# A change to a kernel

A Trainium2 kernel in raw Bass. Each change is traced through the code before it is run; then its result is given, and at the end why.

## The inputs

From the reference program:

~~~python
kernel_name = 'mk_macaron_d1_jaxref_r8_bceeae'
_drawn_inputs = setup_inputs
def setup_inputs(seed: int=0):
    np.random.seed(seed)
    _w = jnp.asarray
    def _L0_attn_setup():
        import jax, jax.numpy as jnp
        import numpy as np
        B, S, E, H = (2, 256, 128, 16)
        D = E // H
        key = jax.random.key(seed)
        ks = jax.random.split(key, 5)
        return {'hidden_states': jax.random.normal(ks[0], (B, S, E), dtype=jnp.float32), 'c_attn_w': jax.random.normal(ks[1], (E, 3 * E), dtype=jnp.float32) * 0.02, 'c_attn_b': jax.random.normal(ks[2], (3 * E,), dtype=jnp.float32) * 0.02, 'c_proj_w': jax.random.normal(ks[3], (E, E), dtype=jnp.float32) * 0.02, 'c_proj_b': jax.random.normal(ks[4], (E,), dtype=jnp.float32) * 0.02}
    _L0_attn_in = _L0_attn_setup()
    def _L0_ffn_setup():
        import jax, jax.numpy as jnp
        import numpy as np
        H, I, E_ROUTED, TOP_K = (128, 352, 7, 2)
        B, S = (4, 256)
        def _expert(h, g, u, d):
            return jnp.einsum('...i,hi->...h', jax.nn.silu(h @ g.T) * (h @ u.T), d)
        key = jax.random.key(seed)
        ks = jax.random.split(key, 10)
        sc = 0.02
        return {'x': jax.random.normal(ks[0], (B, S, H), dtype=jnp.float32), 'sg': jax.random.normal(ks[1], (I, H), dtype=jnp.float32) * sc, 'su': jax.random.normal(ks[2], (I, H), dtype=jnp.float32) * sc, 'sd': jax.random.normal(ks[3], (H, I), dtype=jnp.float32) * sc, 'rg': jax.random.normal(ks[4], (E_ROUTED, I, H), dtype=jnp.float32) * sc, 'ru': jax.random.normal(ks[5], (E_ROUTED, I, H), dtype=jnp.float32) * sc, 'rd': jax.random.normal(ks[6], (E_ROUTED, H, I), dtype=jnp.float32) * sc, 'wr': jax.random.normal(ks[7], (E_ROUTED, H), dtype=jnp.float32) * sc, 'rb': jnp.zeros((E_ROUTED,), dtype=jnp.float32)}
    _L0_ffn_in = _L0_ffn_setup()
    _d = {'L0_attn_hidden_states': _L0_attn_in['hidden_states'], 'L0_attn_c_attn_w': _L0_attn_in['c_attn_w'], 'L0_attn_c_attn_b': _L0_attn_in['c_attn_b'], 'L0_attn_c_proj_w': _L0_attn_in['c_proj_w'], 'L0_attn_c_proj_b': _L0_attn_in['c_proj_b'], 'L0_ffn_sg': _L0_ffn_in['sg'], 'L0_ffn_su': _L0_ffn_in['su'], 'L0_ffn_sd': _L0_ffn_in['sd'], 'L0_ffn_rg': _L0_ffn_in['rg'], 'L0_ffn_ru': _L0_ffn_in['ru'], 'L0_ffn_rd': _L0_ffn_in['rd'], 'L0_ffn_wr': _L0_ffn_in['wr'], 'L0_ffn_rb': _L0_ffn_in['rb']}
    _x0 = _d['L0_attn_hidden_states']
    _d['L0_attn_hidden_states'] = jax.random.normal(jax.random.fold_in(jax.random.key(seed), 1), (2, 1024, 128), dtype=_x0.dtype)
    del _x0
    return _d
def setup_inputs(seed=0):
    import zlib
    import numpy as np
    out = dict(_drawn_inputs(seed))
    spreads = {'L0_ffn_rb': (0.0, 0.8)}
    factors = {'L0_attn_c_attn_w': 8.0,
     'L0_attn_c_attn_b': 8.0,
     'L0_attn_c_proj_w': 8.0,
     'L0_attn_c_proj_b': 2.77,
     'L0_ffn_sg': 5.527,
     'L0_ffn_su': 5.253,
     'L0_ffn_sd': 5.278,
     'L0_ffn_rg': 8.0,
     'L0_ffn_ru': 8.0,
     'L0_ffn_rd': 8.0,
     'L0_ffn_wr': 8.0}
    for name, (base, spread) in spreads.items():
        noise = np.random.default_rng([zlib.crc32(name.encode()), seed]).standard_normal(out[name].shape)
        drawn = base * np.exp(spread * noise) if base else spread * noise
        out[name] = jnp.asarray(drawn.astype(out[name].dtype))
    for name, factor in factors.items():
        out[name] = (out[name] * factor).astype(out[name].dtype)
    return out
~~~

## The kernel

This version passes the check below. Parts that the changes do not touch are left out, as marked.

~~~python
from contextlib import ExitStack
import numpy as np
import concourse.bass as bass
from concourse import mybir
F32 = mybir.dt.float32
F32R = mybir.dt.float32r
BF16 = mybir.dt.bfloat16
ALU = mybir.AluOpType
ACT = mybir.ActivationFunctionType
AX = mybir.AxisListType
P = 128
BATCH, SEQ, EMB = 2, 1024, 128
HEADS, HDIM = 16, 8
TOKENS = BATCH * SEQ
TT = TOKENS // P
CHUNK = 512
NCH = TOKENS // CHUNK
TPC = CHUNK // P
HID, ROUTED = 352, 7
# ... lines 20 to 23 left out
GROUPS = BATCH * HEADS // 4
GPB = GROUPS // BATCH
KT = SEQ // P
NGATE = 8
def at(start, n):
    return slice(start, start + n) if isinstance(start, int) else bass.ds(start, n)
HT = [(0, P), (P, P), (2 * P, HID - 2 * P)]
GH, GL, UH, UL, DN = 0, HID, 2 * HID, 3 * HID, 4 * HID
WCOLS = 4 * HID + 3 * 2 * EMB
ACOLS = 3 * P
NJ = (2 * TOKENS + ROUTED * (P - 1)) // P
SPAN = 2 * TT
# ... lines 36 to 47 left out
assert sum(n for _, n in BATCHES) == NJ and {WHOLE, FIRST} <= {j for j, _ in BATCHES}
BATCH_OF = [b for b, (_, n) in enumerate(BATCHES) for _ in range(n)]
BEFORE = (13, 11)
JOBS = [[("s", t) for t in range(b)] + [("r", j) for j in range(NJ)] + [("s", t) for t in range(b, TT)]
        for b in BEFORE]
NQ = NJ + TT
def shared_done(f, c):
    return max(q + 1 for q, (kind, t) in enumerate(JOBS[f]) if kind == "s" and t // TPC == c)
# ... lines 56 to 58 left out
ONE_AT_AGAIN = (43, NQ)
ONE_UP = (45, NQ)
def at_bank(f, q):
    return AT_BANKS[q % 2 if ONE_AT[f] <= q < ONE_AT_AGAIN[f] else 0]
def up_bank(f, q):
    return q % 2 if q < ONE_UP[f] else 0
def batch_at(f, step):
    for b, (j, _) in enumerate(BATCHES):
# ... lines 67 to 75 left out
def maxima():
    runs = []
    for i in range(KT):
# ... lines 79 to 84 left out
MAXES = maxima()
NMAX = len(MAXES)
PER_HEAD = 3
UNITS = [(kt, half, tuple(range(j, j + per)))
         for kt in range(KT) for half in range(2) if kt < 4 * (half + 1)
         for per in [min(4, CHUNK // (CHUNK * (half + 1) - max(kt * P, CHUNK * half)))]
         for per in [(1, 1, 2, 2, 4)[per]]
         for j in range(0, 4, per)]
NU = len(UNITS)
FIRST_UNIT = [min(n for n, (kt, _, _) in enumerate(UNITS) if kt == k) for k in range(KT)] + [NU]
DIAGONAL_UNITS = [sum(1 for kt, half, _ in UNITS if kt == k and half == k // 4) for k in range(KT)]
# ... lines 96 to 107 left out
                [("max", 1, n) for n in range(1, LEAD)]
LOOPED = GROUPS - 2
LOOP3 = LOOPED // 3
LOOP, LAST_BUT_ONE, LAST = 0, 1, 2
# ... lines 112 to 118 stand in the diff
RING_END = RING0[LAST] + RINGN * (GROUPS - 1) + len(RINGS[LAST])
def count(p, u, each, more):
    return p * (3 * each) + (u * each + more)
def loads(p, u, d):
    return p + ((u + d) // 3 + 1)
G_BANK, U_BANK, Y_BANK, Z_BANK, R_BANK = (0, 2), (1, 3), 4, 6, 7
AT_BANKS = (5, 7)
N_BANKS = (5, 4)
RING, SLOTS, O_BANK = (2, 7, 3), (0, 1, 4), (5, 6)
# ... lines 128 to 132 left out
RING_LAST = RING0[LAST] + RINGN * (GROUPS - 1)
EARLY_BANKS = [RING[((GROUPS - 1) % 3 * RINGN + RING0[LAST] + k) % 3] for k in range(3)]
# ... lines 135 to 137 left out
R_BANKS = [[R_BANK, R_BANK], [EARLY_BANKS[0], R_BANK]]
# ... lines 139 to 148 left out
def place_memory(K, ctx):
# ... lines 150 to 153 left out
    K.z_dram = [K.nc.dram_tensor(f"z_rows{f}", (SORTED, ROW), F32, kind="Internal").ap() for f in range(2)]
    K.y_dram = [K.nc.dram_tensor(f"y_rows{f}", (SPARES + 2 * TOKENS, EMB), F32, kind="Internal").ap() for f in range(2)]
    K.q_dram = K.nc.dram_tensor("q_stack", (GROUPS * 4, 32, SEQ), F32, kind="Internal").ap()
    K.k_dram = K.nc.dram_tensor("k_stack", (GROUPS * 4, 32, SEQ), F32, kind="Internal").ap()
    K.out_tiles = K.result.rearrange("b (t p) e -> p (b t) e", p=P)
    K.x = sb("x", [P, TT, EMB])
    K.wall = sb("wall", [P, EXPERTS * WCOLS], F32R)
    K.small = {}
    for w in ("q", "k", "v", "p"):
        for part in ("h", "l"):
            K.small[w + part] = sb(f"w{w}_{part}", [P, EMB], F32R)
    K.rw = sb("rw", [P, 2 * NGATE], F32R)
    K.ident = sb("ident", [P, P])
    K.ident_b = sb("ident_b", [P, P], BF16)
    K.mask_b = sb("mask_b", [P, P], BF16)
    K.b_q = sb("b_q", [P, 1])
    K.b_k = sb("b_k", [P, 1])
    K.b_v = sb("b_v", [P, EMB])
    K.b_p = sb("b_p", [P, EMB])
    K.rb_row = sb("rb_row", [P, NGATE])
    K.rank = sb("rank", [P, NGATE])
    K.rank_i = sb("rank_i", [P, NGATE], mybir.dt.int32)
    K.lane_i = sb("lane_i", [P, 1], mybir.dt.int32)
    K.lane = sb("lane", [P, 1])
    K.stats = sb("stats", [P, 2, TPC, 6])
    K.mv = sb("mv", [P, 2, TPC, 2])
    K.var_e = sb("var_e", [P, 2, TPC])
    K.half_neg = sb("half_neg", [P, TPC])
    K.rstd = sb("rstd", [P, 2, TPC])
    K.m_neg = sb("m_neg", [P, 2, TPC])
    K.mr_neg = sb("mr_neg", [P, 2, TPC])
    K.z0 = sb("z0", [P, TPC, EMB])
    K.before_b = sb("before_b", [P, P], BF16)
    K.ones_b = sb("ones_b", [P, P], BF16)
    K.tile0 = sb("tile0", [P, NJ])
    K.ids = sb("ids", [P, TT])
    K.again = sb("again", [P, NGATE, TT])
    K.zero = sb("zero", [P, ROW])
    K.w = sb("w", [P, 2, TT])
    K.region = sb("region", [P, NGATE])
    K.spare = sb("spare", [P, NJ])
    K.rows_at = sb("rows_at", [P, NJ], mybir.dt.int32)
    K.d_run = sb("d_run", [P, NGATE * TT])
    K.d_cnt = sb("d_cnt", [P, N_CNT, NGATE])
    K.d_used = sb("d_used", [P, 1 + NGATE])
    K.pad_at = sb("pad_at", [P, ROUTED], mybir.dt.int32)
    K.to_row = sb("to_row", [P, NJ], mybir.dt.int32)
    K.slots = sb("slots", [P, SPAN], mybir.dt.int32)
    K.e_row = sb("e_row", [P, NJ])
    K.id_row = sb("id_row", [P, NJ])
    K.w_at = sb("w_at", [P, NJ], mybir.dt.int32)
    with ExitStack() as s:
        zt = [sb(f"zt_{part}", [P, TOKENS], F32R, scope=s) for part in ("h", "l")]
        with ExitStack() as s2:
            K.silu = sb("silu", [P, 2, HID], scope=s2)
# ... lines 209 to 225 left out
            with ExitStack() as s3:
                K.nat = {w: sb(f"nat_{w}", [P, EXPERTS, 3, EMB], scope=s3) for w in ("g", "u")}
                K.nat["d"] = sb("nat_d", [P, EXPERTS * HID + 32], scope=s3)
# ... lines 229 to 267 left out
        K.zrow[1] = sb("zrow_late", [P, TT, ROW], scope=s)
    zrows = [[rows[:, c * TPC:(c + 1) * TPC, 0:EMB] for c in range(NCH)] for rows in K.zrow]
    K.z = [zrows[0], [K.z0[:, :, :], z1[:, :, :]] * 2, zrows[1]]
# ... lines 271 to 273 left out
    K.yc = [(yc0, yc1)[c // 2][:, c % 2] for c in range(NCH)]
    with ExitStack() as s:
        K.o_all = sb("o_all", [P, GROUPS + 1, KT, 32], scope=s)
        K.probs = sb("probs", [P, 2, 4, SEQ], scope=s)
        K.vg = sb("vg", [P, KT, 4, 32], scope=s)
        K.queries = [None, None, sb("queries2", [P, SEQ], F32R, scope=s)]
        K.ot = sb("ot", [P, 2, CHUNK], scope=s)
        K.queries[0] = sb("queries0", [P, SEQ], F32R, scope=s)
        K.v_all = sb("v_all", [P, GROUPS, KT, 32], scope=s)
        K.queries[1] = sb("queries1", [P, SEQ], F32R, scope=s)
        K.rsum = sb("rsum", [P, 16, 1], scope=s)
        K.mxp = sb("mxp", [P, 4, KT, PER_HEAD], scope=s)
        K.nmax = sb("nmax", [P, 4, KT], scope=s)
        K.mm_hl = sb("mm_hl", [P, 4, 2, KT], F32R, scope=s)
        K.m_rows = sb("m_rows", [64, P], F32R, scope=s)
    K.psum = ctx.enter_context(K.nc.psum_tensor("psum", [P, 8, CHUNK], F32))
    K.ld = {n: sem(f"ld_{n}") for n in ("nat", "nat2", "small", "bias", "const", "out")}
    K.ld_x = [sem(f"ld_x{b}") for b in range(BATCH)]
    K.passed = sem("passed")
    K.consts = sem("consts")
    K.tp_pe, K.tp_hi, K.tp_lo = sem("tp_pe"), sem("tp_hi"), sem("tp_lo")
    K.sw_hi, K.sw_lo = sem("sw_hi"), sem("sw_lo")
    K.padded, K.blank, K.cleared, K.padded0 = sem("padded"), sem("blank"), sem("cleared"), sem("act_padded")
    K.NS = [{n: sem(f"n{k}_{n}") for n in
                  ("bn", "mv", "rstd", "z", "tr", "hi", "lo")} for k in range(3)]
    K.RS = {n: sem(f"r_{n}") for n in ROUTE_STEPS}
    K.FF = [{n: sem(f"f{k}_{n}") for n in
                 ("up", "silu", "act", "tr", "hi", "lo", "down", "yev", "ids", "zt", "zhi", "zlo", "mix", "weighted")} for k in range(2)]
    K.z_sc = [sem(f"z_sc{h}") for h in range(2)]
    K.spares, K.given = sem("spares"), sem("given")
    K.numbered, K.rows_known = sem("numbered"), sem("rows_known")
    K.blank_rows = [sem(f"blank_rows{f}") for f in range(2)]
    K.z_ld = [sem(f"z_ld{b}") for b in range(len(BATCHES))]
    K.y_st = [sem(f"y_st{v}") for v in range(RING_Y)]
    K.y_ld = [sem(f"y_ld{c}") for c in range(NCH)]
    K.consts2 = sem("consts2")
    K.rested, K.rests = sem("rested"), 0
    K.A = {n: sem(f"a_{n}") for n in
            ("q1", "q1f", "q1h", "q1l", "q", "qf", "qh", "ql", "v", "vev", "vb", "init",
             "ring", "taken", "mm", "sp", "ex", "mk", "pv", "oev", "vg", "ready", "nm", "rs", "vi", "og", "otr", "oh", "ol", "op", "bp", "xup")}
    K.q_st = [sem(f"q_st{c}") for c in range(NCH)]
    K.k_st = [sem(f"k_st{c}") for c in range(NCH)]
    K.ld_k = [sem(f"ld_k{u}") for u in range(3)]
    K.ld_r = [sem(f"ld_r{u}") for u in range(3)]
# ... lines 318 to 321 left out
def bank(K, n):
    return K.psum[:, n, :]
def alone(K, e):
    e.sem_inc(K.passed, 1)
def norm_stats_dve(K, k, c):
# ... lines 327 to 331 left out
    for t in range(TPC):
        e.bn_stats(K.stats[:, v, t, :], K.x[:, c * TPC + t, :]).then_inc(K.NS[k]["bn"], 1)
    e.wait_ge(K.NS[k]["bn"], TPC * (c + 1))
    for t in range(TPC):
        ins = e.bn_aggr(K.mv[:, v, t, :], K.stats[:, v, t, :])
    ins.then_inc(K.NS[k]["mv"], 1)
def norm_rstd_pool(K, k, c):
    e, v = K.nc.gpsimd, c % 2
    e.wait_ge(K.NS[k]["mv"], c + 1)
    done = K.NS[k]["rstd"]
    e.tensor_scalar(K.var_e[:, v, :], K.mv[:, v, :, 1], LN_EPS, None, ALU.add).then_inc(done, 1)
    if z_on_act(k, c):
        e.tensor_scalar(K.m_neg[:, v, :], K.mv[:, v, :, 0], -1.0, None, ALU.mult).then_inc(done, 1)
        e.wait_ge(done, 4 * c + 2)
        e.tensor_tensor(K.rstd[:, v, :], K.var_e[:, v, :], K.half_neg[:, :], ALU.pow).then_inc(done, 1)
        e.wait_ge(done, 4 * c + 3)
        e.tensor_tensor(K.mr_neg[:, v, :], K.m_neg[:, v, :], K.rstd[:, v, :], ALU.mult).then_inc(done, 1)
    else:
        e.wait_ge(done, 4 * c + 1)
        e.tensor_tensor(K.rstd[:, v, :], K.var_e[:, v, :], K.half_neg[:, :], ALU.pow).then_inc(done, 3)
# ... lines 352 to 370 left out
def norm_tr_pe(K, k, c):
# ... lines 372 to 374 left out
    elif k == 1:
        e.wait_ge(K.FF[0]["act"], ONE_UP[0] if c == 1 else NQ)
    elif k == 2 and c == 0:
        e.wait_ge(K.A["taken"], RING_LAST)
# ... lines 379 to 396 left out
def logits_pe(K, f, k, c):
# ... lines 398 to 401 left out
    if f == 1 and c == 0:
        e.wait_ge(K.A["taken"], RING_LAST + 1)
# ... lines 404 to 411 left out
ROUTE_STEPS = {"log": NCH, "biased": 1, "step": 12, "apart": 1, "tanh": 1, "w": 2, "pos": 1, "cnt": 13, "slot": 5, "at": 8}
# ... lines 413 to 420 left out
def router_logits_dve(K, f, h):
# ... lines 422 to 426 left out
    logits = bank(K, R_BANKS[f][h])[:, t0 * 2 * NGATE:t1 * 2 * NGATE].rearrange("p (t e) -> p t e", e=2 * NGATE)
    e.tensor_tensor(r_log, logits[:, :, 0:NGATE], K.rb_row[:, :].unsqueeze(1).to_broadcast([P, n, NGATE]),
                    ALU.add).then_inc(s["biased"], 1)
    e.wait_ge(s["biased"], routed(f, h, "biased", 1))
    e.tensor_tensor(r_log, r_log, logits[:, :, NGATE:], ALU.add).then_inc(s["step"], 1)
# ... lines 432 to 443 left out
        e.tensor_reduce(r_m, r_log, AX.X, ALU.max).then_inc(s["step"], 1)
        return
    e.wait_ge(s["step"], routed(f, h, "step", 2))
    e.tensor_tensor(r_c, r_log, wide_of(r_m), ALU.is_equal).then_inc(s["step"], 1)
    e.wait_ge(s["step"], routed(f, h, "step", 3))
    e.tensor_tensor(r_c, r_c, rank, ALU.mult).then_inc(s["step"], 1)
    e.wait_ge(s["step"], routed(f, h, "step", 4))
    e.tensor_reduce(code, r_c, AX.X, ALU.max).then_inc(s["step"], 1)
    e.wait_ge(s["step"], routed(f, h, "step", 5))
    e.tensor_tensor(sel[:, 0], r_c, wide_of(code), ALU.is_equal).then_inc(s["step"], 1)
    e.wait_ge(s["step"], routed(f, h, "step", 6))
    e.scalar_tensor_tensor(r_w, sel[:, 0], MASKED, r_log, ALU.mult, ALU.add).then_inc(s["step"], 1)
    e.wait_ge(s["step"], routed(f, h, "step", 7))
    e.tensor_reduce(r_p2, r_w, AX.X, ALU.max).then_inc(s["step"], 1)
    e.wait_ge(s["step"], routed(f, h, "step", 8))
    e.tensor_tensor(r_c, r_w, wide_of(r_p2), ALU.is_equal).then_inc(s["step"], 1)
    e.tensor_tensor(K.r_d[:, ts], r_m, r_p2, ALU.subtract).then_inc(s["apart"], 1)
    e.wait_ge(s["step"], routed(f, h, "step", 9))
    e.tensor_tensor(r_c, r_c, rank, ALU.mult).then_inc(s["step"], 1)
    e.wait_ge(s["apart"], routed(f, h, "apart", 1))
    e.wait_ge(s["step"], routed(f, h, "step", 10))
    e.tensor_reduce(r_m, r_c, AX.X, ALU.max).then_inc(s["step"], 1)
    e.wait_ge(s["step"], routed(f, h, "step", 11))
    e.tensor_tensor(sel[:, 1], r_c, wide_of(r_m), ALU.is_equal).then_inc(s["step"], 1)
def weights_tanh_act(K, f):
    K.nc.scalar.wait_ge(K.RS["apart"], routed(f, 1, "apart", 1))
    K.nc.scalar.activation(K.r_t[:, :], K.r_d[:, :], ACT.Tanh, scale=0.5).then_inc(K.RS["tanh"], 1)
def weights_dve(K, f):
    e, s = K.nc.vector, K.RS
    e.wait_ge(s["tanh"], f + 1)
# ... lines 474 to 490 left out
def cnt(K, n, experts=NGATE):
# ... lines 492 to 502 left out
    before = counted(K, f, h, 0).rearrange("p (e g) -> p e g", e=NGATE)
# ... lines 504 to 617 left out
def up_pe(K, f, q, base):
    e, s = K.nc.tensor, K.FF[f]
    kind, n = JOBS[f][q]
    if kind == "s":
        e.wait_ge(K.NS[2 * f]["lo"], n // TPC + 1)
        zh, zl = K.zt_h[2 * f][:, n * P:(n + 1) * P], K.zt_l[2 * f][:, n * P:(n + 1) * P]
    else:
        b = BATCH_OF[n]
        cols = slice((n - BATCHES[b][0]) * P, (n - BATCHES[b][0] + 1) * P)
        e.wait_ge(s["zlo"], b + 1)
        zh, zl = K.zs_h[:, b % 2, cols], K.zs_l[:, b % 2, cols]
    if q >= ONE_UP[f]:
        e.wait_ge(s["act"], q)
    elif q >= 2:
        e.wait_ge(s["act"], q - 1)
    if f == 1 and q == 0:
        e.wait_ge(K.RS["slot"], routed(f, 0, "slot", 1))
    for hi, lo, b in ((GH, GL, G_BANK[up_bank(f, q)]), (UH, UL, U_BANK[up_bank(f, q)])):
        dst = bank(K, b)[:, 0:HID]
        e.matmul(dst, zh, weight(K, base, hi, HID), start=True, stop=False)
        e.matmul(dst, zh, weight(K, base, lo, HID), start=False, stop=False)
        ins = e.matmul(dst, zl, weight(K, base, hi, HID), start=False, stop=True)
    ins.then_inc(s["up"], 1)
def act_tr_pe(K, f, q):
# ... lines 642 to 687 left out
def load_place(K, f, j):
    if j in (0, WHOLE):
        K.nc.tensor.wait_ge(K.RS["at"], routed(f, 0 if j == 0 else 1, "at", 8))
    _, got = K.nc.values_load_multi_w_load_instructions(
# ... lines 692 to 694 left out
def ffn_pe(K, f):
    e, bases = K.nc.tensor, {}
    for step in range(NQ + 2):
# ... lines 698 to 700 left out
            e.wait_ge(K.tp_lo, TP_FIRST)
        for what, c in (FRONT_PE if f == 0 else TAIL_PE).get(step, ()):
            late_pe(K, f, what, c)
        b = batch_at(f, step)
# ... lines 705 to 711 stand in the diff
                bases[step + 1] = load_place(K, f, JOBS[f][step + 1][1])
        for what, c in BETWEEN_PE[f].get(step, ()):
            late_pe(K, f, what, c)
        if 0 <= step - 1 < NQ:
            act_tr_pe(K, f, step - 1)
        if step >= 2:
            down_pe(K, f, step - 2, bases.get(step - 2, 0))
def silu_act(K, f, q):
    e, s = K.nc.scalar, K.FF[f]
    e.wait_ge(s["up"], q + 1)
    e.activation(K.silu[:, q % 2, :], bank(K, G_BANK[up_bank(f, q)])[:, 0:HID], ACT.Silu).then_inc(s["silu"], 1)
def hi_act(K, f, q):
    e, s = K.nc.scalar, K.FF[f]
    e.wait_ge(s["tr"], q + 1)
    if q >= 2:
        e.wait_ge(s["down"], q - 1)
    e.copy(K.at_h[:, q % 2, :], bank(K, at_bank(f, q))[:, 0:ACOLS]).then_inc(s["hi"], 1)
def rows_hi_act(K, f, b):
# ... lines 730 to 732 left out
    if b >= 2:
        e.wait_ge(s["up"], BEFORE[f] + BATCHES[b - 1][0])
    e.copy(K.zs_h[:, b % 2, 0:n * P], bank(K, Z_BANK)[:, 0:n * P]).then_inc(s["zhi"], 1)
def ffn_act(K, f):
    for step in range(NQ + 1):
        if f == 0 and TP_FIRST + step < NTP:
            weights_hi_act(K, TP_FIRST + step)
        for what, c in TAIL_ACT.get(step, ()) if f == 1 else ():
            late_act(K, f, what, c)
# ... lines 742 to 748 stand in the diff
        if step >= 1:
            hi_act(K, f, step - 1)
        for what, c in BEHIND_ACT[f].get(step, ()):
            late_act(K, f, what, c)
def act_dve(K, f, q):
    e, s = K.nc.vector, K.FF[f]
    e.wait_ge(s["silu"], q + 1)
    if q >= 2:
        e.wait_ge(s["tr"], q - 1)
    act, silu, up = K.act[:, q % 2, 0:HID], K.silu[:, q % 2, :], bank(K, U_BANK[up_bank(f, q)])[:, 0:HID]
    e.tensor_tensor(act, silu, up, ALU.mult).then_inc(s["act"], 1)
def lo_dve(K, f, q):
    e, s = K.nc.vector, K.FF[f]
    e.wait_ge(s["hi"], q + 1)
    e.tensor_tensor(K.at_l[:, q % 2, :], bank(K, at_bank(f, q))[:, 0:ACOLS], K.at_h[:, q % 2, :].bitcast(F32), ALU.subtract)\
     .then_inc(s["lo"], 1)
def rows_ids_dve(K, f, b):
# ... lines 766 to 783 left out
def yev_dve(K, f, q):
    e, s = K.nc.vector, K.FF[f]
    kind, n = JOBS[f][q]
    y = bank(K, Y_BANK)
    e.wait_ge(s["down"], q + 1)
    if kind == "r":
# ... lines 790 to 809 left out
def weigh_act(K, f, c):
# ... lines 811 to 813 left out
    for t in range(TPC):
        y = K.yc[c][:, 1, t, :]
        ins = e.activation(y, y, ACT.Copy, scale=K.w[:, 1, c * TPC + t:c * TPC + t + 1])
# ... lines 817 to 823 stand in the diff
        b = batch_at(f, step)
        if b is not None:
            rows_lo_dve(K, f, b)
        if step < NQ:
            act_dve(K, f, step)
        if 0 <= step - 1 < NQ:
# ... lines 830 to 834 left out
        for what, c in BEHIND_DVE[f].get(step, ()):
            late_dve(K, f, what, c)
# ... lines 837 to 839 left out
    e.indirect_dma_start(K.z_dram[f], bass.IndirectOffsetOnAxis(ap=K.slots[:, g:g + 1], axis=0),
                         K.zrow[f][:, t, :], None).then_inc(K.z_sc[t // HALF], 16)
    pause_pool(K, f == 1 and t < HALF)
def pause_pool(K, in_attention=False):
# ... lines 844 to 853 left out
    e.indirect_dma_start(K.y_dram[f], bass.IndirectOffsetOnAxis(ap=K.to_row[:, j:j + 1], axis=0),
                         K.ys[:, j % RING_Y, :], None).then_inc(K.y_st[j % RING_Y], 16)
def sort_part_pool(K, f, h, first=0, last=SPAN):
    e, (t0, t1) = K.nc.gpsimd, PARTS[h]
    if first == 0:
        if f == 1:
            e.wait_ge(K.blank_rows[f], 16 * FILLS * LOOPED)
        e.wait_ge(K.numbered, 2 * f + h + 1)
        e.wait_ge(K.NS[2 * f]["z"], t1 // TPC)
        e.wait_ge(K.RS["slot"], routed(f, h, "slot", 5))
    for g in [r * TT + t for t in range(t0, t1) for r in range(2)][first:last]:
        sort_pool(K, f, g)
def scatters_pool(K, f):
    for j in range(NJ):
# ... lines 868 to 872 left out
        if f == 0 and j in FRONT_POOL:
            norm_rstd_pool(K, 1, FRONT_POOL[j])
def sorts(f, h):
    return 16 * (f + 1) * 2 * HALF
def pads_sp(K):
    e = K.nc.sync
    e.wait_ge(K.RS["cnt"], routed(0, 1, "cnt", 4))
    _, rows = K.nc.values_load_multi_w_load_instructions(
# ... lines 881 to 884 left out
def rows_load_sp(K, f):
    e = K.nc.sync
    for b, (j0, n) in enumerate(BATCHES):
# ... lines 888 to 892 left out
        _, rows = K.nc.values_load_multi_w_load_instructions(
# ... lines 894 to 921 left out
def start_sp(K):
    e = K.nc.sync
    for b in range(BATCH):
        e.dma_start(K.x[:, b * KT:(b + 1) * KT, :], K.tokens[b].rearrange("(t p) e -> p t e", p=P)).then_inc(K.ld_x[b], 16)
# ... lines 926 to 934 left out
    e.dma_start(K.nat["d"][:, 0:HID], K.down_s).then_inc(K.ld["nat"], 16)
    nat_rows("g", None)
    nat_rows("u", None)
    e.dma_start(K.nat["d"][:, HID:EXPERTS * HID].rearrange("p (e i) -> p e i", i=HID), K.down_r.rearrange("e h i -> h e i"))\
# ... lines 939 to 952 left out
def blank_part_sp(K, p, u):
    flat = K.z_dram[1].rearrange("r c -> (r c)").rearrange("(a g n) -> a g n", a=FILLS * LOOPED, g=GROUPS * 4)
    zeros = K.q_dram[:, 0:8, :].rearrange("g r t -> g (r t)")[:, 0:flat.shape[2]]
    for k in range(FILLS):
        K.nc.sync.dma_start(flat[at(count(p, u, FILLS, k), 1)].rearrange("a g n -> (a g) n"), zeros)\
# ... lines 958 to 969 left out
def start_pool(K):
# ... lines 971 to 999 left out
    e.memset(K.nat["d"][:, EXPERTS * HID:], 0.0).then_inc(K.consts2, 1)
# ... lines 1001 to 1008 left out
    e.memset(K.silu[:, :, :], 0.0).then_inc(K.consts2, 1)
# ... lines 1010 to 1017 left out
def pad_pool(K, f):
    if f == 1:
        K.nc.gpsimd.wait_ge(K.A["pv"], GROUPS * KT + 1)
    K.nc.gpsimd.memset(K.act[:, :, HID:], 0.0).then_inc(K.padded0, 1)
# ... lines 1022 to 1028 left out
def keys_clear(K, u):
    for p in range(0, P, GROUPS * 4):
        K.nc.sync.dma_start(K.keys[u][p:p + GROUPS * 4, :, :].bitcast(F32), K.q_dram[:, 0:4, :]).then_inc(K.cleared, 16)
def keys_cleared(n):
    return 16 * n * P // (GROUPS * 4)
# ... lines 1034 to 1039 left out
def weights_pe(K, m):
# ... lines 1041 to 1048 left out
    for k, (i0, n) in enumerate(HT):
        if w == "d":
            ins = e.transpose(bank(K, TP_BANK[m])[:, k * P:(k + 1) * P], K.nat["d"][:, x * HID + i0:x * HID + i0 + P],
# ... lines 1052 to 1064 left out
def split_out(K, m):
# ... lines 1066 to 1070 left out
    return bank(K, TP_BANK[m])[:, 0:HID], K.wall[:, hi:hi + HID], K.wall[:, lo:lo + HID]
def weights_hi_act(K, m):
    src, hi, _ = split_out(K, m)
    K.nc.scalar.wait_ge(K.tp_pe, m + 1)
    if TP_GROUPS[m][0] == "d":
        K.nc.scalar.activation(hi, src, ACT.Copy, scale=0.5).then_inc(K.tp_hi, 1)
# ... lines 1077 to 1101 left out
def q1_pe(K, c):
# ... lines 1103 to 1106 left out
    elif c:
        e.wait_ge(K.FF[0]["yev"], NQ)
    three(K, e, bank(K, Q1_BANK[c]), (K.small["qh"][:, :], K.small["ql"][:, :]), (K.zt_h[1][:, cols], K.zt_l[1][:, cols]))\
        .then_inc(K.A["q1"], 1)
# ... lines 1111 to 1134 left out
def q1_act(K, c):
    e, u = K.nc.scalar, c % 2
    e.wait_ge(K.A["q1"], c + 1)
# ... lines 1138 to 1144 left out
def v_act(K, c):
    e, b, half = K.nc.scalar, c // 2, c % 2
    e.wait_ge(K.A["v"], c + 1)
    dst = K.v_all[:, b * GPB:(b + 1) * GPB, half * TPC:(half + 1) * TPC, :].rearrange("p g t m -> p t g m")
    e.copy(dst, bank(K, V_BANK[c]).rearrange("p (t g m) -> p t g m", g=GPB, m=32)).then_inc(K.A["vev"], 1)
def v_bias_pool(K, c):
# ... lines 1151 to 1153 left out
    for t in range(half * TPC, (half + 1) * TPC):
        dst = K.v_all[:, b * GPB:(b + 1) * GPB, t, :]
# ... lines 1156 to 1204 left out
def ring_pe(K, what, d, n, p, u, r, r_bank, start=False):
    e, v = K.nc.tensor, (u + d) % 3
    if not start:
        e.wait_ge(K.A["taken"], r - 2)
    if r == RING_LAST:
        e.wait_ge(K.A["xup"], 1)
    elif r > RING_LAST:
        e.wait_ge(K.NS[2]["lo"], 2)
    if what == "max":
        if n == 0:
            e.wait_ge(K.ld_k[v], 80 * loads(p, u, d))
        ins = m_unit_pe(K, n, r_bank, v)
    elif what == "mrow":
        e.wait_ge(K.A["mm"], count(p, u, 1, d + 2))
        ins = e.transpose(bank(K, r_bank)[0:32, 0:P],
                          K.mm_hl[:, 2 * n:2 * n + 2, :, :].bitcast(F32).rearrange("p j a i -> p (j a i)"), K.ident[:, :])
    else:
        e.wait_ge(K.A["oev"], count(p, u, 2, 2 * d + n + 2))
        for t in range(4):
            ins = e.transpose(bank(K, r_bank)[:, t * P:(t + 1) * P], K.ot[:, n, t * P:(t + 1) * P], K.ident[:, :])
    ins.then_inc(K.A["ring"], 1)
def unit_pe(K, p, u, d, n, start=False):
    e = K.nc.tensor
    kt, half, heads = UNITS[n]
    v = (u + d) % 3
    if not start:
        e.wait_ge(K.A["ex"], count(p, u, NU, d * NU + n - 2))
    if n == 0:
        e.wait_ge(K.ld_r[v], 64 * loads(p, u, d))
    q0, q1 = max(kt * P, half * CHUNK), (half + 1) * CHUNK
    for m, j in enumerate(heads):
        ins = e.matmul(slot(K, u, d, n)[:, m * (q1 - q0):(m + 1) * (q1 - q0)],
                       K.keys[v][:, j, kt * P:(kt + 1) * P], K.queries[v][:, q0:q1], start=True, stop=True)
    ins.then_inc(K.A["sp"], 1)
def slot(K, u, d, n):
    return bank(K, SLOTS[((u + d) * NU + n) % 3])
def pv_pe(K, p, u, kt, half):
    e = K.nc.tensor
    if half == kt // 4:
        e.wait_ge(K.A["mk"], count(p, u, KT, kt + 1))
    else:
        e.wait_ge(K.A["ex"], count(p, u, NU, FIRST_UNIT[kt + 1]))
    if kt == 0:
        e.wait_ge(K.A["vg"], count(p, u, 1, 1))
        e.wait_ge(K.A["oev"], count(p, u, 2, 1))
    q0, q1 = max(kt * P, half * CHUNK), (half + 1) * CHUNK
    for j in range(4):
        ins = e.matmul(bank(K, O_BANK[half])[32 * j:32 * j + 32, q0 - half * CHUNK:CHUNK],
                       K.vg[:, kt, j, :], K.probs[:, kt % 2, j, q0:q1],
                       start=(kt == 0), stop=(kt == 4 * half + 3), skip_group_check=True)
    if half == 1:
        ins.then_inc(K.A["pv"], 1)
def pe_body(K, p, u, kind):
    ring, took, early, products = RINGS[kind], 0, list(EARLY_PE[kind]), list(PRODUCTS)
    units = [(0, n) for n in range(FIRST_UNIT[1], NU)] + ([(1, n) for n in range(FIRST_UNIT[1])] if kind != LAST else [])
    for what in ORDERS[kind]:
        if what == "U":
            unit_pe(K, p, u, *units.pop(0))
        elif what == "R":
            kind_of, dd, n = ring[took]
            number = count(p, u, RINGN, RING0[kind] + took)
            ring_pe(K, kind_of, dd, n, p, u, number, RING[(u * RINGN + RING0[kind] + took) % 3])
            took += 1
        elif what == "E":
            late_pe(K, 1, *early.pop(0))
        elif what == "W":
            awake_pe(K, p, u, units[0][1] if units else NU)
        else:
            pv_pe(K, p, u, *products.pop(0))
    assert took == len(ring) and not early and not units and not products
def awake_pe(K, p, u, n):
    K.nc.tensor.wait_ge(K.A["ex"], count(p, u, NU, n - 2))
    busy_pe(K, slot(K, u, 0, n))
def busy_pe(K, dst):
    for _ in range(2):
        K.nc.tensor.matmul(dst, K.ones_b[:, :], K.ident_b[:, :].unsqueeze(1).to_broadcast([P, CHUNK // P, P]), start=True,
                           stop=True, skip_group_check=True)
SECOND_PE = {11: (("n_tr", 2),), 14: (("q1", 2),), 15: (("n_tr", 3),), 19: (("q1", 3),), 21: (("q", 2),),
# ... lines 1283 to 1286 left out
def attn_pe(K):
    e = K.nc.tensor
    for r, (what, d, n) in enumerate(RING_PROLOGUE):
# ... lines 1290 to 1293 left out
        for step, c in SECOND_PE.get(r, ()):
# ... lines 1295 to 1300 left out
        ring_pe(K, what, d, n, 0, 0, r, RING[r % 3], start=r < 3)
    e.sem_inc(K.A["pv"], 1)
    for n in range(len(RING_PROLOGUE) - UNITS_FROM, FIRST_UNIT[1]):
        unit_pe(K, 0, 0, 0, n, start=n < 3)
    for p in range(LOOP3):
        for u in range(3):
# ... lines 1307 to 1315 stand in the diff
    if what == "max":
        if n == 0:
            e.wait_ge(K.A["nm"], count(p, u, 2, 2 * d + 1))
        i, _, nb, heads, which = MAXES[n]
        scores = bank(K, r_bank)[:, 0:len(heads) * nb * P].rearrange("p (h k) -> p h k", h=len(heads))
        e.tensor_reduce(K.mxp[:, heads[0]:heads[-1] + 1, i, which], scores, AX.X, ALU.max).then_inc(K.A["taken"], 1)
        if n == NMAX - 1:
            e.wait_ge(K.A["taken"], r + 1)
            e.wait_ge(K.A["mm"], count(p, u, 1, d + 1))
            e.tensor_reduce(K.nmax[:, :, :], K.mxp[:, :, :, :], AX.X, ALU.max, negate=True).then_inc(K.A["nm"], 1)
            e.wait_ge(K.A["nm"], count(p, u, 2, 2 * d + 2))
            e.tensor_copy(K.mm_hl[:, 0:4, 0, :], K.nmax[:, :, :]).then_inc(K.A["nm"], 1)
            e.wait_ge(K.A["nm"], count(p, u, 2, 2 * d + 3))
            e.tensor_tensor(K.mm_hl[:, 0:4, 1, :], K.nmax[:, :, :], K.mm_hl[:, 0:4, 0, :].bitcast(F32),
                            ALU.subtract).then_inc(K.A["mm"], 1)
    elif what == "mrow":
        if not start:
            e.wait_ge(K.ld_r[(u + d - 1) % 3], 64 * loads(p, u, d - 1))
        e.tensor_copy(K.m_rows[32 * n:32 * n + 32, :], bank(K, r_bank)[0:32, 0:P]).then_inc(K.A["taken"], 1)
    else:
        b = bank(K, r_bank).rearrange("p (m c) -> p m c", c=32)
        e.wait_ge(K.A["taken"], r)
        e.reciprocal(K.rsum[:, :, :], b[:, :, HDIM:HDIM + 1]).then_inc(K.A["rs"], 1)
        e.wait_ge(K.A["rs"], count(p, u, 2, 2 * d + n + 2))
        dst = K.o_all[:, at(count(p, u, 1, d + 1), 1), 4 * n:4 * n + 4, :].rearrange("p g t (j c) -> p (g t j) c", c=HDIM)
        e.tensor_tensor(dst, b[:, :, 0:HDIM], K.rsum[:, :, :].to_broadcast([P, 16, HDIM]), ALU.mult)\
         .then_inc(K.A["taken"], 1)
def dve_body(K, p, u, kind):
    for k, (what, d, n) in enumerate(RINGS[kind]):
        for step, c in EARLY_DVE.get((kind, k), ()):
            late_dve(K, 1, step, c)
        number = count(p, u, RINGN, RING0[kind] + k)
        ring_dve(K, what, d, n, p, u, number, RING[(u * RINGN + RING0[kind] + k) % 3])
def attn_dve(K):
# ... lines 1350 to 1352 left out
    for r, (what, d, n) in enumerate(RING_PROLOGUE):
        for step, c in SECOND_DVE.get(r, ()):
            late_dve(K, 0, step, c)
        ring_dve(K, what, d, n, 0, 0, r, RING[r % 3], start=True)
    for p in range(LOOP3):
        for u in range(3):
# ... lines 1359 to 1365 stand in the diff
    e.wait_ge(K.A["sp"], count(p, u, NU, d * NU + n + 1))
    if n == FIRST_UNIT[kt] and not start:
        e.wait_ge(K.A["pv"], count(p, u, KT, d * KT + kt))
    q0, q1 = max(kt * P, half * CHUNK), (half + 1) * CHUNK
    src = slot(K, u, d, n)[:, 0:len(heads) * (q1 - q0)].rearrange("p (m q) -> p m q", q=q1 - q0)
    e.activation(K.probs[:, kt % 2, heads[0]:heads[-1] + 1, q0:q1], src, ACT.Exp, scale=SCALE).then_inc(K.A["ex"], 1)
def oev_act(K, p, u, kind, half):
    e = K.nc.scalar
    e.wait_ge(K.A["pv"], count(p, u, KT, 4 * half + 5))
    if half == 0:
        at0 = RINGS[LAST_BUT_ONE if kind == LAST else LOOP].index(("out", 0, 0)) + RING0[LOOP] - RINGN
    else:
        at0 = RINGS[kind].index(("out", -1, 1)) + RING0[kind]
    e.wait_ge(K.A["ring"], count(p, u, RINGN, at0 + 1))
    e.copy(K.ot[:, half, :], bank(K, O_BANK[half])).then_inc(K.A["oev"], 1)
def act_body(K, p, u, kind):
    for step in range(KT):
        d, kt = (0, step + 1) if step + 1 < KT else (1, 0)
        if d == 0 or kind != LAST:
            for n in range(FIRST_UNIT[kt], FIRST_UNIT[kt + 1]):
                unit_act(K, p, u, d, n)
                for what, c in EARLY_ACT.get((kind, step, n - FIRST_UNIT[kt]), ()):
                    late_act(K, 1, what, c)
        if step == 4:
            oev_act(K, p, u, kind, 0)
    oev_act(K, p, u, kind, 1)
def attn_act(K):
# ... lines 1393 to 1398 left out
        unit_act(K, 0, 0, 0, n, start=True)
    for p in range(LOOP3):
        for u in range(3):
            act_body(K, p, u, LOOP)
    act_body(K, LOOP3, 0, LAST_BUT_ONE)
    act_body(K, LOOP3, 1, LAST)
def mask_pool(K, p, u, kt):
    e = K.nc.gpsimd
    e.wait_ge(K.A["ex"], count(p, u, NU, FIRST_UNIT[kt] + DIAGONAL_UNITS[kt]))
    alone(K, e)
    blk = K.probs[:, kt % 2, :, kt * P:(kt + 1) * P]
    e.affine_select(out=blk, in_=blk, compare_op=ALU.is_ge, fill=0.0, base=0,
                    pattern=[[0, 4], [1, P]], channel_multiplier=-1).then_inc(K.A["mk"], 1)
def vg_pool(K, p, u, start=False):
    e = K.nc.gpsimd
    if not start:
        e.wait_ge(K.A["pv"], count(p, u, KT, 1))
    src = K.v_all[:, at(count(p, u, 1, 0), 1), :, :].rearrange("p g t (j c) -> p (g t j) c", c=HDIM)
# ... lines 1417 to 1431 stand in the diff
    e.wait_ge(K.NS[1]["tr"], NCH)
    e.memset(K.vg[:, :, :, :], 0.0).then_inc(K.A["vi"], 1)
    e.memset(K.ot[:, :, :], 1.0).then_inc(K.A["ready"], 1)
# ... lines 1435 to 1437 left out
def attn_pool(K):
    e = K.nc.gpsimd
    e.wait_ge(K.A["vb"], NCH)
    for p in range(LOOP3):
        for u in range(3):
            pool_body(K, p, u, LOOP)
    pool_body(K, LOOP3, 0, LAST_BUT_ONE)
    pool_body(K, LOOP3, 1, LAST)
# ... lines 1446 to 1448 left out
def queries_load(K, p, u, d):
    v, row = (u + d) % 3, count(p, u, 4, 4 * d)
    K.nc.sync.dma_start(K.queries[v][:, :].bitcast(F32), K.q_dram[at(row, 4)].rearrange("g r t -> (g r) t"))\
     .then_inc(K.ld_k[v], 16)
def keys_load(K, p, u, d):
    v, row = (u + d) % 3, count(p, u, 4, 4 * d)
# ... lines 1455 to 1457 left out
def rows_load(K, p, u, d, r):
# ... lines 1459 to 1461 left out
    for j in range(4):
        if j % 2 == 0:
            e.wait_ge(K.A["taken"], r + (j // 2 + 1))
        dst = K.queries[v][32 * j:32 * j + 2, :].bitcast(F32).rearrange("p (i q) -> p i q", q=P)
        e.dma_start(dst, K.m_rows[2 * KT * j:2 * KT * (j + 1), :].bitcast(F32)).then_inc(K.ld_r[v], 16)
def sp_body(K, p, u, kind):
    if kind == LOOP:
        K.nc.sync.wait_ge(K.A["sp"], count(p, u, NU, 1))
        stack_load(K, p, u, 2)
    rows_load(K, p, u, 1, count(p, u, RINGN, RING0[kind] + RINGS[kind].index(("mrow", 1, 0))))
    if kind == LOOP:
        blank_part_sp(K, p, u)
def attn_sp(K):
# ... lines 1475 to 1500 left out
    for p in range(LOOP3):
        for u in range(3):
            sp_body(K, p, u, LOOP)
    sp_body(K, LOOP3, 0, LAST_BUT_ONE)
def proj_tr_pe(K, c):
    e, u = K.nc.tensor, c % 2
    if c < 2:
        e.wait_ge(K.A["taken"], RING_LAST - 2 + c)
# ... lines 1509 to 1520 left out
    ins.then_inc(K.A["op"], 1)
def gather_act(K, c):
    e, b, u = K.nc.scalar, c // 2, c % 2
# ... lines 1524 to 1529 stand in the diff
    src = K.o_all[:, 1 + b * GPB:1 + (b + 1) * GPB, TPC * (c % 2):TPC * (c % 2) + TPC, :]
    e.copy(K.ao_f[:, u, :].rearrange("p (t g m) -> p g t m", g=GPB, m=32), src).then_inc(K.A["og"], 1)
def proj_act(K, c):
# ... lines 1533 to 1546 left out
def proj_bias_pool(K):
    e = K.nc.gpsimd
    e.wait_ge(K.NS[1]["z"], NCH)
    for c in range(NCH):
# ... lines 1551 to 1583 stand in the diff
    elif step == "proj":
        proj_mm(K, c)
    elif step == "norm_tr":
        norm_tr_pe(K, 2, c)
    elif step == "logits":
# ... lines 1589 to 1594 stand in the diff
        q1_pe(K, c)
    elif step == "q":
        q_pe(K, c)
    else:
        v_pe(K, c)
def late_act(K, f, step, c):
    if step == "gather":
        gather_act(K, c)
    elif step == "proj":
        proj_act(K, c)
    elif step == "norm_hi":
        norm_hi_act(K, 2, c)
    elif step == "z":
# ... lines 1608 to 1613 stand in the diff
        norm_z_act(K, 1, c)
    elif step == "n_hi":
        norm_hi_act(K, 1, c)
    elif step == "q1":
# ... lines 1618 to 1622 left out
def late_dve(K, f, step, c):
    if step == "proj_lo":
# ... lines 1625 to 1628 left out
    elif step == "stats":
# ... lines 1630 to 1633 left out
    elif step == "norm_lo":
        norm_lo_dve(K, 2, c)
    elif step == "router":
        router_dve(K, f, *c)
    elif step == "places":
# ... lines 1639 to 1655 left out
def build(nc, tokens, attn_w, attn_b, proj_w, proj_b, gate_s, up_s, down_s, gate_r, up_r, down_r,
          route_w, route_b, result):
    K = Chip()
    K.nc, K.tokens, K.result = nc, tokens, result
    K.attn_w, K.attn_b, K.proj_w, K.proj_b = attn_w, attn_b, proj_w, proj_b
# ... lines 1661 to 1663 left out
    with ExitStack() as ctx:
# ... lines 1665 to 1667 left out
        def _(e):
# ... lines 1669 to 1676 left out
        def _(e):
# ... lines 1678 to 1696 left out
        def _(e):
# ... lines 1698 to 1729 left out
        def _(e):
            start_pool(K)
            for c in range(NCH):
                norm_rstd_pool(K, 0, c)
            sort_part_pool(K, 0, 0)
            sort_part_pool(K, 0, 1)
# ... lines 1736 to 1738 left out
            norm_rstd_pool(K, 1, 2)
            norm_rstd_pool(K, 1, 3)
            outputs_pool(K)
            v_bias_pool(K, 2)
# ... lines 1743 to 1755 stand in the diff
        def _(e):
            for c in range(NCH):
                if c == 2:
                    weights_first_dve(K)
# ... lines 1760 to 1778 left out
def kernel(**inputs):
# ... lines 1780 to 1783 left out
    for name in _INS:
        a = np.ascontiguousarray(inputs["L0_" + name])
        arrays["in_" + name] = a
        args.append(nc.dram_tensor("in_" + name, a.shape, mybir.dt.from_np(a.dtype), kind="ExternalInput").ap())
    out = nc.dram_tensor("out", (BATCH, SEQ, EMB), F32, kind="ExternalOutput").ap()
# ... lines 1789 to 1791 left out
~~~

## The check

Each version is built for the chip and then run in the instruction-level simulator with its race detector on. The run must end, and the outputs must be finite and agree with the reference within bounds. A version can fail by a data race, a semaphore race, a deadlock, NaN or inf, wrong values, a read of memory that it has not written, or a refusal by the build. The simulator fills memory that was never written with NaN and refuses most reads of bytes that still belong to an earlier tile.

## Change 1, to the kernel above

~~~diff
--- before.py
+++ after.py
@@ -112,7 +112,7 @@
 RINGS = [ring_of_body(True, True), ring_of_body(True, False), ring_of_body(False, False)]
 ORDERS = ["RRUUURRbaURUURRRUUUbRRRUUURRaRRUUURRRUURbaRUUURRRbaRURUURURUURURUaRRRUURRRaaURURRURUURRUURUa",
           "RRUUURRbaURUUURRRUUUbRRRUUURRaRRUUURRRUURbaRUUURRRbaRRUUUUUURRUUaUEaEaUUREUUEUUaUU",
-          "UUUbRUUUaEUUUbEUUUaEUUUbEUUUaUUUbUUaUUUaEUUUUWaRWaWaWW"]
+          "UUUbERUUUaEUUUbEUUUaEUUUbUUUaEUUUbUUaUUUaUUUUaREaaW"]
 PRODUCTS = [(kt, half) for kt in range(KT) for half in range(kt // 4, 2)]
 RINGN = len(RINGS[LOOP])
 RING0 = [len(RING_PROLOGUE), len(RING_PROLOGUE), len(RING_PROLOGUE) + len(RINGS[LAST_BUT_ONE]) - RINGN]
@@ -705,7 +705,8 @@
         if b is not None:
             rows_tr_pe(K, f, b)
         if step < NQ:
-            up_pe(K, f, step, bases.get(step, 0))
+            if f == 0 or step > 0:
+                up_pe(K, f, step, bases.get(step, 0))
             for _ in range(AWAKE[f].get(step, 0)):
                 busy_pe(K, bank(K, Y_BANK))
             if JOBS[f][step + 1:step + 2] and JOBS[f][step + 1][0] == "r":
@@ -742,7 +743,7 @@
         b = batch_at(f, step)
         if b is not None:
             rows_hi_act(K, f, b)
-        if step < NQ:
+        if step < NQ and (f == 0 or step > 0):
             silu_act(K, f, step)
         for what, c in BETWEEN_ACT[f].get(step, ()):
             late_act(K, f, what, c)
@@ -817,7 +818,7 @@
     ins.then_inc(K.FF[f]["weighted"], 1)
 def ffn_dve(K, f):
     for step in range(NQ + 2):
-        for what, c in (FRONT_DVE if f == 0 else TAIL_DVE).get(step, ()):
+        for what, c in FRONT_DVE.get(step, ()) if f == 0 else ():
             late_dve(K, f, what, c)
         if f == 0 and TP_FIRST + step < NTP:
             weights_lo_dve(K, TP_FIRST + step)
@@ -1307,9 +1308,7 @@
             pe_body(K, p, u, LOOP)
     pe_body(K, LOOP3, 0, LAST_BUT_ONE)
     pe_body(K, LOOP3, 1, LAST)
-    ring_pe(K, "out", -1, 1, GROUPS // 3, GROUPS % 3, RING_END, RING[RING_END % 3])
-    for _ in range(4):
-        awake_pe(K, LOOP3, 1, NU)
+    ring_pe(K, "out", -1, 1, GROUPS // 3, GROUPS % 3, RING_END, O_BANK[0])
 def ring_dve(K, what, d, n, p, u, r, r_bank, start=False):
     e = K.nc.vector
     e.wait_ge(K.A["ring"], r + 1)
@@ -1359,7 +1358,7 @@
             dve_body(K, p, u, LOOP)
     dve_body(K, LOOP3, 0, LAST_BUT_ONE)
     dve_body(K, LOOP3, 1, LAST)
-    ring_dve(K, "out", -1, 1, GROUPS // 3, GROUPS % 3, RING_END, RING[RING_END % 3])
+    ring_dve(K, "out", -1, 1, GROUPS // 3, GROUPS % 3, RING_END, O_BANK[0])
 def unit_act(K, p, u, d, n, start=False):
     e = K.nc.scalar
     kt, half, heads = UNITS[n]
@@ -1417,15 +1416,18 @@
     dst = K.vg[:, :, :, :].rearrange("p t j c -> p (t j) c")[:, :, 0:HDIM]
     e.tensor_copy(dst, src).then_inc(K.A["vg"], 1)
 def pool_body(K, p, u, kind):
-    vg_pool(K, p, u)
-    for kt in range(KT):
-        if kind == LAST and kt < 2:
-            norm_rstd_pool(K, 2, kt)
+    if kind == LAST:
+        mask_pool(K, p, u, 0)
+        norm_rstd_pool(K, 2, 0)
+        vg_pool(K, p, u)
+        norm_rstd_pool(K, 2, 1)
+    else:
+        vg_pool(K, p, u)
+        mask_pool(K, p, u, 0)
+    for kt in range(1, KT):
         mask_pool(K, p, u, kt)
         if kind == LAST and kt == 2:
             ids_pool(K, 1, 0)
-        if kind == LAST and kt == 5:
-            sort_part_pool(K, 1, 0, 0, 1)
 def outputs_pool(K):
     e = K.nc.gpsimd
     e.wait_ge(K.FF[0]["yev"], NQ)
@@ -1524,6 +1526,8 @@
     if c == 0:
         e.wait_ge(K.A["taken"], RING0[LAST_BUT_ONE] + RINGN * (GROUPS - 2))
     if c == 2:
+        e.wait_ge(K.A["taken"], RING_END)
+    elif c == 3:
         e.wait_ge(K.A["taken"], RING_END + 1)
     if c >= 2:
         e.wait_ge(K.A["otr"], c - 1)
@@ -1551,33 +1555,32 @@
         xc = K.x[:, c * TPC:(c + 1) * TPC, :]
         e.tensor_tensor(xc, xc, K.b_p[:, :].unsqueeze(1).to_broadcast([P, TPC, EMB]), ALU.add).then_inc(K.A["bp"], 1)
 EARLY_PE = [(), (("proj_tr", 0), ("proj_tr", 1), ("proj", 0), ("proj", 1)),
-            (("norm_tr", 0), ("norm_tr", 1), ("logits", 0), ("logits", 1), ("places", 0))]
+            (("norm_tr", 0), ("norm_tr", 1), ("logits", 0), ("logits", 1), ("places", 0), ("up", 0))]
 EARLY_ACT = {(LAST_BUT_ONE, 1, 0): (("gather", 0),), (LAST_BUT_ONE, 2, 0): (("gather", 1),),
              (LAST_BUT_ONE, 5, 1): (("proj", 0),), (LAST_BUT_ONE, 6, 0): (("proj", 1),),
-             (LAST, 0, 7): (("norm_hi", 0),), (LAST, 1, 2): (("norm_hi", 1),)}
+             (LAST, 0, 5): (("norm_hi", 0),), (LAST, 1, 0): (("norm_hi", 1),), (LAST, 6, 0): (("silu", 0),)}
 EARLY_DVE = {(LAST_BUT_ONE, len(RINGS[LAST_BUT_ONE]) - 1): (("proj_lo", 0), ("proj_lo", 1)),
-             (LAST, 0): (("x", 0), ("stats", 0), ("x", 1), ("stats", 1), ("z", 0), ("z", 1), ("norm_lo", 0), ("norm_lo", 1)),
-             (LAST, 1): (("router", (0, 0)), ("router", (0, 1)), ("places", 0),
+             (LAST, 0): (("x", 0), ("stats", 0), ("x", 1), ("stats", 1), ("z", 0), ("z", 1)),
+             (LAST, 1): (("norm_lo", 0), ("norm_lo", 1), ("router", (0, 0)), ("router", (0, 1)), ("places", 0),
                          ("segments", 0), ("lists", (0, 0)), ("lists", (0, 1)), ("lists", (0, 2)), ("lists", (0, 3)))}
 FRONT_PE = {3: (("places", 1),), 45: (("n_tr", 0),), 46: (("q1", 0),), 47: (("n_tr", 1),), 48: (("q", 0), ("q1", 1)),
             50: (("q", 1),), 51: (("v", 0),), 52: (("v", 1),)}
-BETWEEN_ACT = [{46: (("q1", 0),), 48: (("q", 0), ("q1", 1)), 50: (("q", 1),)}, {}]
+BETWEEN_ACT = [{46: (("q1", 0),), 48: (("q", 0), ("q1", 1)), 50: (("q", 1),)}, {3: (("norm_hi", 2),)}]
 BEHIND_ACT = [{20: (("tanh", 0),), 40: (("weigh", 0),), 42: (("weigh", 1),), 43: (("n_z", 0),), 44: (("n_hi", 0),), 45: (("n_z", 1),),
               46: (("n_hi", 1),), 51: (("v", 0),), 52: (("v", 1),)},
-              {1: (("z", 2),), 2: (("z", 3),), 3: (("norm_hi", 2),), 4: (("norm_hi", 3),), 20: (("tanh", 0),), 38: (("weigh", 0),), 40: (("weigh", 1),)}]
+              {2: (("z", 2),), 3: (("z", 3),), 4: (("norm_hi", 3),), 20: (("tanh", 0),), 38: (("weigh", 0),), 40: (("weigh", 1),)}]
 FRONT_DVE = {0: (("router", (1, 0)), ("router", (1, 1))), 2: (("segments", 0), ("lists", (0, 0)), ("lists", (0, 1)), ("lists", (0, 2)), ("lists", (0, 3))), 4: (("places", 1),),
              7: (("segments", 1),), 8: (("lists", (1, 0)),), 9: (("lists", (1, 1)), ("lists", (1, 2))), 10: (("lists", (1, 3)),)}
 BEHIND_DVE = [{22: (("weights", 0),), 40: (("mix", 0),), 41: (("n_stats", 0),), 42: (("mix", 1),), 43: (("n_stats", 1),), 44: (("n_lo", 0),),
               46: (("q1_lo", 0), ("n_lo", 1)), 48: (("q_lo", 0), ("q1_lo", 1)), 50: (("q_lo", 1),)},
-              {0: (("x", 2), ("stats", 2)), 1: (("x", 3), ("stats", 3)), 3: (("norm_lo", 2),), 4: (("norm_lo", 3),),
+              {0: (("proj_lo", 2), ("proj_lo", 3)), 1: (("x", 2), ("stats", 2), ("x", 3), ("stats", 3)), 3: (("norm_lo", 2),), 4: (("norm_lo", 3),),
                5: (("router", (1, 0)), ("router", (1, 1))), 6: (("places", 1),), 8: (("segments", 1),), 9: (("lists", (1, 0)),),
                10: (("lists", (1, 1)),), 11: (("lists", (1, 2)),), 12: (("lists", (1, 3)),), 22: (("weights", 0),),
                38: (("mix", 0),), 40: (("mix", 1),)}]
 FRONT_POOL = {26: 0, 28: 1}
-TAIL_PE = {0: (("proj_tr", 2), ("proj_tr", 3)), 1: (("proj", 2), ("proj", 3)), 7: (("places", 1),)}
-BETWEEN_PE = [{}, {3: (("norm_tr", 2),), 4: (("logits", 2), ("norm_tr", 3)), 5: (("logits", 3),)}]
+TAIL_PE = {2: (("proj", 2), ("proj", 3)), 7: (("places", 1),)}
+BETWEEN_PE = [{}, {1: (("proj_tr", 2), ("proj_tr", 3)), 3: (("norm_tr", 2),), 4: (("logits", 2), ("norm_tr", 3)), 5: (("logits", 3),)}]
 TAIL_ACT = {0: (("gather", 2), ("gather", 3), ("proj", 2), ("proj", 3))}
-TAIL_DVE = {0: (("proj_lo", 2), ("proj_lo", 3))}
 def late_pe(K, f, step, c):
     if step == "proj_tr":
         proj_tr_pe(K, c)
@@ -1589,6 +1592,9 @@
         logits_pe(K, 1, 2, c)
     elif step == "places":
         places_pe(K, f, c)
+    elif step == "up":
+        K.nc.tensor.wait_ge(K.A["ex"], count(LOOP3, 1, NU, NU))
+        up_pe(K, f, c, 0)
     elif step == "n_tr":
         norm_tr_pe(K, 1, c)
     elif step == "q1":
@@ -1608,6 +1614,8 @@
         norm_z_act(K, 2, c)
     elif step == "tanh":
         weights_tanh_act(K, f)
+    elif step == "silu":
+        silu_act(K, f, c)
     elif step == "weigh":
         weigh_act(K, f, c)
     elif step == "n_z":
@@ -1743,13 +1751,13 @@
             v_bias_pool(K, 3)
             proj_bias_pool(K)
             attn_pool(K)
-            sort_part_pool(K, 1, 0, 1, 4)
+            sort_part_pool(K, 1, 0, 0, 3)
             pad_pool(K, 1)
-            sort_part_pool(K, 1, 0, 4, 7)
+            sort_part_pool(K, 1, 0, 3, 5)
             norm_rstd_pool(K, 2, 2)
             norm_rstd_pool(K, 2, 3)
             ids_pool(K, 1, 1)
-            sort_part_pool(K, 1, 0, 7)
+            sort_part_pool(K, 1, 0, 5)
             sort_part_pool(K, 1, 1)
             scatters_pool(K, 1)
         @block.vector
~~~

### Trace

1. The diff, hunk by hunk.
- `ORDERS[LAST]`: a new PE order, six `E`, one `W`.
- `ffn_pe`/`ffn_act`: `up_pe` and `silu_act` for f=1, step 0 leave the FFN loops.
- `ffn_dve`: `TAIL_DVE` goes.
- `attn_pe`/`attn_dve`: the last `ring_*` uses `O_BANK[0]` (bank 5); four `awake_pe` calls go.
- `pool_body`: for LAST, mask 0 and rstd 0 come before `vg_pool`; one early sort goes.
- `gather_act`: c=2 waits `taken` RING_END, c=3 waits RING_END+1.
- Tables: `("up", 0)` and `("silu", 0)` become early work; norm_hi, norm_lo, x, stats, z, proj_tr and proj move.
- `late_pe`/`late_act`: new branches. Pool: sort split 0-3, 3-5, 5-.

2. Counts of the order string. The units per kt are 8, 8, 6, 5, 4, 4, 2, 1, so NU = 38 and `FIRST_UNIT` = 0, 8, 16, 22, 27, 31, 35, 37, 38. LAST needs units 8 to 37, which is 30. The new string has U in runs 3,3,3,3,3,3,3,2,3,4 = 30, products b a b a b a b a a a a a = 12, R = 2, E = 6. `PRODUCTS` holds 8 + 4 = 12, and `EARLY_PE[LAST]` now holds 6. The final assert of `pe_body` holds.

3. Does the new Pool order deadlock? In LAST, `mask_pool(…, 0)` waits for exps of group 7's kt 0, issued at the end of the LAST_BUT_ONE ACT body. `norm_rstd_pool(K, 2, 0)` waits `mv` >= 1 from DVE's stats 0, which precedes ring 0 of LAST. `vg_pool` waits `pv` 7*8+1 = 57, group 6 complete. PE's first `b` waits `vg`, and DVE's `z` 1 waits rstd 1, behind `vg`. None of these needs a LAST product, so the chain runs.

4. Does moving norm_lo behind ring 0 of LAST stall? PE runs U8-U10, b, E (norm_tr 0), R, U11-U13, so `ring` reaches RING_LAST+1 and DVE reaches norm_lo 0. ACT runs norm_hi 0 after unit 13, already issued by PE. Norm_hi 1 follows unit 16, and norm_tr 1 was issued after the first `a`. The second R waits `NS[2]["lo"]` >= 2, and DVE does both norm_lo before it waits for that ring. The bank waits inside `norm_tr_pe` are partly left out. The printed waits show no cycle.

5. Does the early up wait on something behind it? `K.nc.tensor.wait_ge(K.A["ex"], count(LOOP3, 1, NU, NU))` asks 2*114 + 38 + 38 = 304, which is unit 37's increment. ACT issues `silu` only after that unit, at key (LAST, 6, 0). The `slot` wait is met by DVE's `places` before ring 1. ACT's silu then waits `up` >= 1, and its `oev_act` half 1 follows. PE's remaining `a a` depend on masks and not on oev half 1. No cycle arises.

6. Are banks 0 and 1 free when the early up writes them? `G_BANK[0]` = 0 and `U_BANK[0]` = 1, since `up_bank(1, 0)` = 0 % 2 = 0. SLOTS are banks 0, 1, 4, read by exps only. The wait for 304 covers every exp, so the readers are finished.

7. What does PE do after this up? The string ends `aREaaW`. The sixth E is `up_pe(K, 1, 0, 0)`, then products (6,1) and (7,1), which go to O bank 6, then `W`. At W, `units` is empty, so the call is `awake_pe(K, 2, 1, 38)`. It runs `busy_pe(K, slot(K, u, 0, n))`, and `SLOTS[((u + d) * NU + n) % 3]` gives (38 + 38) % 3 = 76 % 3 = 1, so SLOTS[1] = bank 1. That is the bank holding the up projection of job 0.

8. What does `busy_pe` leave there? It issues two matmuls of `ones_b` against a broadcast `ident_b`, `start=True`, over all 512 columns. The result is ones.T @ identity, 1.0 in every element (by the names of the constants; their setup is left out). On the Trainium skill's PSUM page, a matmul that starts a group clears the written bits of the whole bank over its quadrants and overwrites its output. The 352 columns of `up` are therefore gone. The build accepts it.

9. Could DVE read bank 1 before W? `act_dve(K, 1, 0)` runs in `ffn_dve`, behind the last `ring_dve` in attn_dve. That one does `e.wait_ge(K.A["ring"], r + 1)` with r = RING_END, and PE increments it on the transposes issued after pe_body, hence after W. The Trainium skill states that matmuls start and complete in program order. So the read always comes after the overwrite: an ordered wrong value and not a race. No later matmul restores job 0, because `ffn_pe` skips `up_pe` for f=1, step 0.

10. Size of the damage. `JOBS[1][0]` is ("s", 0), the shared expert on tokens 0 to 127. The activation becomes silu(g) * 1 in place of silu(g) * u. With `su` of scale 0.02*5.253 and 128 inputs, u has spread about 1.2 and either sign. The down product over 352 hidden units is then wrong by an amount comparable with the term itself, in all 128 rows.

11. Remaining places. The last ring in bank 5: the PE waits `oev` 16 + 1 = 17, which includes the evacuation of half 0, so bank 5 is free. The next user, the act transpose of job 0, presumably follows `act`, which comes after DVE's ring read; its lines are left out. `gather` 2 reads tiles 0 to 3 of groups 4 to 7; the last of these is ring RING_LAST+1, so `taken` = RING_END suffices. Gather 3 waits for one more.

12. Does `up_pe(1, 1)`, now ahead of proj_tr 2, touch a live ring bank? It writes banks 2 and 3. The last ring has moved to bank 5, and ring RING_LAST+1 uses EARLY_BANKS[1], whose number depends on the prologue length, left out. It is harmless if that is bank 7, and otherwise a possible race.

13. Does the early `silu` write land on attention memory? `K.silu` lies in a scope closed before the attention buffers open, so the bytes may be shared with `probs`. `pad_pool` waiting for the last `pv` hints at such sharing nearby. Lines 209 to 225 and 271 to 273 are left out; this stays a possible race.

14. Weighing. No deadlock or build refusal shows. The overwrite of bank 1 by the trailing `W` is certain on every schedule and raises no ordering complaint. The races of steps 12 and 13 are only possible. The forecast is a run that ends, with finite but wrong values in the first token tile.

Verdict before the run: it gives wrong values (chance of passing: 4 in 100).

### Result

The version read memory that it had not written, or went out of bounds.

~~~text
RuntimeError: Attempt to read data for sbuf tensor probs (id: 113) accessed memory that's potentially conflicting with
  - silu (line 153, 
~~~

## Trying a fix

Step 13 found it: `silu` shares bytes with `probs` (message cut after `line 153`); `silu_act` ran before product (6,1) read them. It must wait for final `pv`, 65. Steps 7 and 12 need mending too: `W` before the last `E`; `up_pe(1, 1)` waits for the last `taken`.

~~~diff
--- before.py
+++ after.py
@@ -113,5 +113,5 @@
 ORDERS = ["RRUUURRbaURUURRRUUUbRRRUUURRaRRUUURRRUURbaRUUURRRbaRURUURURUURURUaRRRUURRRaaURURRURUURRUURUa",
           "RRUUURRbaURUUURRRUUUbRRRUUURRaRRUUURRRUURbaRUUURRRbaRRUUUUUURRUUaUEaEaUUREUUEUUaUU",
-          "UUUbERUUUaEUUUbEUUUaEUUUbUUUaEUUUbUUaUUUaUUUUaREaaW"]
+          "UUUbERUUUaEUUUbEUUUaEUUUbUUUaEUUUbUUaUUUaUUUUaRWEaa"]
 PRODUCTS = [(kt, half) for kt in range(KT) for half in range(kt // 4, 2)]
 RINGN = len(RINGS[LOOP])
@@ -633,4 +633,6 @@
     if f == 1 and q == 0:
         e.wait_ge(K.RS["slot"], routed(f, 0, "slot", 1))
+    if f == 1 and q == 1:
+        e.wait_ge(K.A["taken"], RING_END + 1)
     for hi, lo, b in ((GH, GL, G_BANK[up_bank(f, q)]), (UH, UL, U_BANK[up_bank(f, q)])):
         dst = bank(K, b)[:, 0:HID]
@@ -1616,4 +1618,5 @@
         weights_tanh_act(K, f)
     elif step == "silu":
+        K.nc.scalar.wait_ge(K.A["pv"], GROUPS * KT + 1)
         silu_act(K, f, c)
     elif step == "weigh":
~~~

The last `pv` follows every mask and product, so no reader of `probs` remains when `silu` is written, and PE's last products do not wait on ACT's silu. `W` now fills bank 1 before the up projection starts there afresh. The `taken` wait needs only rings already issued, so it adds no cycle. The remaining risk lies in left-out bank choices of `proj_tr` and the moved norm steps; a pass is likelier than not. Chance of passing: 77 in 100.

The patched version passed the check.

The pass confirms the three hunks together; none was tested alone, and no chip ran the patched version. The two tensors still share bytes; the `pv` wait puts the silu's write after the last product, so the silu no longer runs beside the last products. That the products were the reader is inferred; a last mask reads `probs` too. The `taken` wait guards a bank that rests on left-out lines; for ring RING_LAST+1 alone, RING_END would do.

## Why change 1 failed

The deciding rule is the check's, seen in its message: most reads of a tensor's bytes that another tensor has taken over are refused. Before the change `silu_act(K, 1, 0)` ran in `ffn_act`, behind `oev_act(K, p, u, kind, 1)`, whose wait 48 + 8 + 9 covers every product. On a chip (not run) the same unordered write could replace probabilities still to be read, by the code's own order.

The trace in hindsight. Step 13 reached the pair, but with step 14 it weighed it as only possible. Step 6 tested only PSUM banks for the early work; step 13 raised the SBUF destination and did not follow it to the reads that come after.

Printed code gave more than a hint. `zt` takes 2 × 2048 × 4 = 16,384 bytes per partition before `silu`. `o_all` takes 9 × 8 × 32 × 4 = 9,216 before `probs`, which spans 32,768. If the two scopes start near each other, `silu` lies inside `probs`. Step 7 noted that two products follow the early up, and step 5 that they do not wait for ACT's evacuation; neither asked whether they read the silu's bytes.

Step 14 forecast a run that ends; it stopped at the read. The overwrite of bank 1 in steps 7 and 8 follows from the code, though no run shows it, since the patched version moved `W` ahead of the up projection from the start. Step 12's race was not shown either: the wait against it went in with the same patch.

To carry over. When work is moved earlier across a phase boundary, check its SBUF destination's scope against the tensors still to be read or written, and find the wait that its old place in the queue had stood behind.
